# A change to a kernel

A Trainium2 kernel in raw Bass. Each change is traced through the code before it is run; then its result is given, and at the end why.

## The inputs

From the reference program:

~~~python
kernel_name = 'mk_flamingo_gated_d4_seqx_r8_8ae23c'
~~~

The reference program's inputs, by name, type and shape:

~~~text
x: float32 [128, 64, 128]
ctx_1024: float32 [128, 64, 128]
mask_BxS_ik0: int32 [128, 64]
mask_Bx1xSxS2_ik1: int32 [128, 1, 64, 64]
mask_BxS2_ik1: int32 [128, 64]
g_xattn: float32 [4]
g_ffn: float32 [4]
L0_xattn_igate_w: float32 [8, 384]
L0_xattn_igate_b: float32 [8]
L0_xattn_fgate_w: float32 [8, 384]
L0_xattn_fgate_b: float32 [8]
L0_xattn_norm_w: float32 [128]
L0_ffn_w1_w: float32 [512, 128]
L0_ffn_w1_s: float32 [512]
L0_ffn_w2_w: float32 [512, 128]
L0_ffn_w2_s: float32 [512]
L0_ffn_h1_w: float32 [512, 512]
L0_ffn_h1_s: float32 [512]
L0_ffn_h2_w: float32 [512, 512]
L0_ffn_h2_s: float32 [512]
L0_ffn_w3_w: float32 [128, 512]
L0_ffn_w3_s: float32 [128]
L1_xattn_wq: float32 [128, 128]
L1_xattn_bq: float32 [128]
L1_xattn_wk: float32 [128, 128]
L1_xattn_bk: float32 [128]
L1_xattn_wv: float32 [128, 128]
L1_xattn_bv: float32 [128]
L1_xattn_wo: float32 [128, 128]
L1_xattn_bo: float32 [128]
L1_ffn_w_gate: float32 [384, 128]
L1_ffn_w_up: float32 [384, 128]
L1_ffn_w_down: float32 [128, 384]
L2_xattn_W_out: float32 [128, 128]
L2_xattn_b_out: float32 [128]
L2_ffn_Wg: float32 [8, 128, 128]
L2_ffn_Wu: float32 [8, 128, 128]
L2_ffn_Wd: float32 [8, 128, 128]
L2_ffn_Wr: float32 [128, 8]
L2_ffn_temperature: float32 [1]
L3_xattn_Wq_w: float32 [128, 128]
L3_xattn_Wq_b: float32 [128]
L3_xattn_Wk_w: float32 [128, 128]
L3_xattn_Wk_b: float32 [128]
L3_ffn_wqkv: float32 [2, 128, 1536]
L3_ffn_q_scale: float32 [2, 64]
L3_ffn_k_scale: float32 [2, 64]
L3_ffn_wo: float32 [2, 512, 128]
L3_ffn_ln_g: float32 [2, 128]
L3_ffn_ln_b: float32 [2, 128]
L3_ffn_w1: float32 [2, 128, 682]
L3_ffn_b1: float32 [2, 682]
L3_ffn_w2: float32 [2, 341, 128]
L3_ffn_b2: float32 [2, 128]
~~~

## The kernel

This version passes the check below. Parts that the changes do not touch are left out, as marked.

~~~python
from contextlib import ExitStack
import numpy as np
import concourse.bass as bass
from concourse import mybir
F32 = mybir.dt.float32
BF16 = mybir.dt.bfloat16
I32 = mybir.dt.int32
I16 = mybir.dt.int16
ALU = mybir.AluOpType
ACT = mybir.ActivationFunctionType
AX = mybir.AxisListType.X
P = 128
S = 64
NB = 128
NT = NB * S // P
PAIRS = NT // 2
CH = 512
# ... lines 18 to 24 left out
class Stage:
# ... lines 26 to 34 left out
    def sb(self, name, shape, dt=F32):
        return self.stack.enter_context(self.nc.sbuf_tensor(f"{self.name}_{name}", list(shape), dt))
    def two(self, name, shape, dt=F32):
        return [self.sb(f"{name}{j}", shape, dt) for j in range(2)]
    def sem(self, name):
        self.sems.append(self.nc.alloc_semaphore(f"{self.name}_{name}"))
        return self.sems[-1]
    def counter(self, name, start=1):
        sem = self.sem(name)
# ... lines 44 to 47 left out
def at(it, j, lag, work, pairs=PAIRS):
    pair, j = it + (j + lag) // 2, (j + lag) % 2
    if not isinstance(pair, int) or 0 <= pair < pairs:
        work(pair, j)
def steps(eng, step, pairs=PAIRS):
    for it in (-1, 0):
# ... lines 54 to 58 left out
    for it in (pairs - 1, pairs):
# ... lines 60 to 63 left out
def done(it, j, back=0):
    return it * 4 + j + 1 + BEFORE - back
def ahead(it, j, more):
    later = done(it, j, -more)
    return min(later, NT + BEFORE) if isinstance(it, int) else later
def at4(it, j, lag, work, quads=QUADS):
    quad, j = it + (j + lag) // 4, (j + lag) % 4
    if not isinstance(quad, int) or 0 <= quad < quads:
        work(quad, j)
def steps4(eng, step, quads=QUADS):
    for it in (-1, 0):
# ... lines 75 to 79 left out
    for it in (quads - 1, quads):
# ... lines 81 to 86 left out
        loaded, filled = st.sem("loaded"), st.sem("filled")
# ... lines 88 to 120 left out
        step, rooted = st.sem("step"), st.sem("rooted")
# ... lines 122 to 140 left out
def normed(dve, m, dst, t, src=None):
    src = m.X if src is None else src
# ... lines 143 to 146 left out
def spread_heads(ap, w):
    return ap[:, :, None].broadcast_to([ap.shape[0], ap.shape[1], w])
def repeat_heads(ap, h):
    return ap[:, None, :].broadcast_to([ap.shape[0], h, ap.shape[1]])
def gated_memory(nc, m, d):
    H, W = 8, 16
# ... lines 153 to 160 left out
        bank = [m.A[j][:, 0:CH].rearrange("p (t k) -> p t k", t=TPC) for j in range(2)]
        sums = [m.B[j][:, 0:TPC * 2 * H].rearrange("p (t h) -> p t h", t=TPC) for j in range(2)]
# ... lines 163 to 186 left out
                def step(it, j):
                    at(it, j, 1, norm_x, CHUNK_PAIRS)
                    at(it, j, -2, add_bias, CHUNK_PAIRS)
# ... lines 190 to 208 left out
                def step(it, j):
                    at(it, j, 0, turn_x, CHUNK_PAIRS)
                    at(it, j, -1, gates, CHUNK_PAIRS)
# ... lines 212 to 218 left out
                def step(it, j):
                    at(it, j, 0, copy_x, CHUNK_PAIRS)
# ... lines 221 to 223 left out
        step, logged, cum = st.sem("step"), st.sem("logged"), st.sem("cum")
# ... lines 225 to 253 left out
        vd = st.two("vd", [P, 2, H // 2, 2, W + 1])
        dmat, cT = st.two("dmat", [P, H, S]), st.two("cT", [P, H // 2, P])
        top, low, den = st.two("top", [P, H]), st.two("low", [P, H]), st.two("den", [P, H])
# ... lines 257 to 261 left out
        ones_set = st.sem("ones_set")
# ... lines 263 to 305 left out
                    dve.tensor_reduce(top[j][:], z, AX, ALU.max).then_inc(e["max_done"][j], 1)
# ... lines 307 to 317 left out
                def outputs(it, j):
                    out = m.A[j][:, 0:H * (W + 1)].rearrange("p (h w) -> p h w", h=H)
                    dve.wait_ge(e["mixed"][j], past(it + 1))
                    dve.tensor_reduce(den[j][:], out[:, :, W:W + 1], AX, ALU.max, apply_absolute_value=True)\
                       .then_inc(e["den_abs"][j], 1)
                    dve.wait_ge(e["den_abs"][j], past(it + 1))
                    dve.wait_ge(e["floored"][j], past(it + 1))
                    dve.tensor_tensor(den[j][:], den[j][:], low[j][:], ALU.max).then_inc(e["den_max"][j], 1)
                    dve.wait_ge(e["den_max"][j], past(it + 1))
                    dve.tensor_scalar(den[j][:], den[j][:], 1e-6, None, ALU.add).then_inc(e["den_eps"][j], 1)
                    dve.wait_ge(e["den_eps"][j], past(it + 1))
                    dve.reciprocal(den[j][:], den[j][:]).then_inc(e["den_inv"][j], 1)
                    dve.wait_ge(e["den_inv"][j], past(it + 1))
                    dve.tensor_tensor(per_head(m.h[:, it * 2 + j, :], H, W), out[:, :, 0:W],
                                      spread_heads(den[j][:], W), ALU.mult).then_inc(e["h_done"][j], 1)
                def step(it, j):
                    at(it, j, -1, weigh)
                    at(it, j, 2, norm_x)
                    at(it, j, -2, outputs)
                    at(it, j, 0, shift)
# ... lines 338 to 354 left out
                def step(it, j):
                    at(it, j, -1, copy_c)
                    at(it, j, 1, copy_x)
                    at(it, j, 0, exps)
# ... lines 359 to 397 left out
                def step(it, j):
                    at(it, j, 0, decays)
                    at(it, j, 0, scores)
                    at(it, j, -1, turn_c)
                    at(it, j, 1, turn_x)
                    at(it, j, -1, mix)
# ... lines 404 to 408 left out
        loaded, scaled = st.sem("loaded"), st.sem("scaled")
# ... lines 410 to 423 left out
                    dve.tensor_reduce(mean[j][:], heads(chunk(it, j)), AX, ALU.add).then_inc(n["sums"][j], 1)
# ... lines 425 to 441 left out
                    dve.tensor_tensor(xs, xs, out[j][:], ALU.add).then_inc(n["added"][j], 1)
# ... lines 443 to 447 left out
                def step(it, j):
                    at(it, j, 0, variance, CHUNK_PAIRS)
                    at(it, j, 1, center, CHUNK_PAIRS)
                    at(it, j, 0, invert, CHUNK_PAIRS)
                    at(it, j, -2, update, CHUNK_PAIRS)
# ... lines 453 to 462 left out
                def step(it, j):
                    at(it, j, 0, root, CHUNK_PAIRS)
                    at(it, j, 1, square, CHUNK_PAIRS)
# ... lines 466 to 480 left out
        last = normed(dve, m, dst[:, t], first + t)
# ... lines 482 to 488 left out
        bank = [m.A[j][:, 0:CH].rearrange("p (t k) -> p t k", t=TPC) for j in range(2)]
# ... lines 490 to 506 left out
                def step(it, j):
                    at(it, j, 1, norm_x, CHUNK_PAIRS)
                    if router:
                        at(it, j, -2, keep, CHUNK_PAIRS)
# ... lines 511 to 525 left out
                def step(it, j):
                    at(it, j, 0, turn, CHUNK_PAIRS)
                    if router:
                        at(it, j, -1, route, CHUNK_PAIRS)
# ... lines 530 to 540 left out
                def step(it, j):
                    at(it, j, 0, copy_x, CHUNK_PAIRS)
# ... lines 543 to 555 left out
        last = dve.bn_stats(m.S6[:, first + k, :], m.X[:, first + k, :])
    return last
def l0_ffn(nc, m, d, own):
    F = 4
    xnT = own.enter_context(nc.sbuf_tensor("l0f_xnT", [P, NT, P], F32))
    sb = lambda n, shape: own.enter_context(nc.sbuf_tensor(f"l0f_{n}", shape, F32))
# ... lines 562 to 568 left out
    with Stage(nc, "l0f") as st:
# ... lines 570 to 573 left out
        down, scaled_y, added = st.sem2("down"), st.sem2("scaled_y"), st.sem2("added")
        banks = [m.A[0][:, 0:CH], m.A[0][:, CH:2 * CH], m.B[0][:, 0:CH], m.B[0][:, CH:2 * CH]], \
# ... lines 576 to 637 left out
def l2_ffn(nc, m, d, own):
    E = 8
# ... lines 640 to 642 left out
    mix = own.enter_context(nc.sbuf_tensor("l2f_mix", [P, NT, E], F32))
    temp = own.enter_context(nc.sbuf_tensor("l2f_temp", [P, 1], F32))
    lower_e = own.enter_context(nc.sbuf_tensor("l2f_lower_e", [P, E, E], F32))
    with Stage(nc, "l2f_in") as st:
        loaded = st.sem("loaded")
# ... lines 648 to 656 left out
    with Stage(nc, "route") as st:
        inh, w, fb, mask, dist = (st.sb(n, [P, NT, E]) for n in ("inh", "w", "fb", "mask", "dist"))
        above, equal = st.sb("above", [P, NT, E, E]), st.sb("equal", [P, NT, E, E])
        total, none, some = st.sb("total", [P, NT]), st.sb("none", [P, NT]), st.sb("some", [P, NT])
        flat = lambda x: x[:].rearrange("p t e -> p (t e)")
        step, exped = st.sem("step"), st.sem("exped")
# ... lines 663 to 711 left out
    with Stage(nc, "l2f") as st:
        gate, hid = st.two("gate", [P, 2, CH]), st.two("hid", [P, 2, CH])
        up, silued, hidden, down = (st.sem2(n) for n in ("up", "silued", "hidden", "down"))
        added = [st.counter(f"added{j}", TPC + 1) for j in range(2)]
        def used(experts):
            return (experts + 1) * TPC + 1
        bank = lambda j, e, n: (m.A, m.B)[e % 2][j][:, n * CH:n * CH + CH]
# ... lines 719 to 744 left out
                def step(it, e):
                    if exists(it):
                        expand(it, e, 0)
                    if exists(before(it, e)[0]):
                        contract(*before(it, e), 1)
                    if exists(it):
                        expand(it, e, 1)
                        contract(it, e, 0)
# ... lines 753 to 779 left out
                def step(it, e):
                    if exists(it):
                        multiply(it, e, 0)
                    if exists(before(it, e)[0]):
                        add(*before(it, e), 1)
                        if e == 0:
                            measure(it - 1, 1)
                    if exists(it):
                        multiply(it, e, 1)
                        add(it, e, 0)
                        if e == E - 1:
                            measure(it, 0)
                each_expert(dve, step)
def attention16(nc, m, d, name, projected, gate_at):
    H, W = 16, 8
    E, R = 4, 4
    G = H // 2
    NW = 2 * (W + 1)
    with Stage(nc, name) as st:
        wo, bo, shift_by = st.sb("wo", [P, P]), st.sb("bo", [1, P]), st.sb("shift_by", [P, P])
        head_of_4 = st.sb("head_of_4", [P, E])
        loads = [(wo[:], d[f"{name}_wo"]), (bo[:], d[f"{name}_bo"])]
# ... lines 802 to 816 left out
        vd = [st.sb(f"vd{j}", [P, 2, G, 2, W + 1]) for j in range(4)]
        prob, pT = st.two("prob", [P, H, S]), st.two("pT", [P, G, P])
        top, inv = st.two("top", [P, R, E]), st.two("inv", [P, H])
        o, oT = st.two("o", [P, P]), st.two("oT", [P, P])
        loaded, masked, ones_set, biased, seen = (st.sem(n) for n in ("loaded", "masked", "ones_set", "biased", "seen"))
# ... lines 822 to 833 left out
        if projected:
            turned_o, y_out = mixes[:, G * NW:G * NW + P], inputs[:, P:2 * P]
        else:
            turned_o, y_out = inputs[:, P:2 * P], inputs[:, 2 * P:3 * P]
        x_in, k_out, v_out = inputs[:, 0:P], inputs[:, P:2 * P], inputs[:, 2 * P:3 * P]
        n_masked = 2 + 7 * projected
        with nc.Block() as block:
# ... lines 841 to 853 left out
                def step(it, j):
                    at4(it, j, 4, load_ctx)
# ... lines 856 to 885 left out
                def step(it, j):
                    at4(it, j, 1, spread_k)
                    if not projected:
                        at4(it, j, 1, apart)
                    at4(it, j, 2, move_x)
                steps4(pool, step)
            @block.vector
            def _(dve):
# ... lines 894 to 904 left out
                def outputs(it, j):
                    dve.wait_ge(mixed, done(it, j))
                    dve.reciprocal(inv[j % 2][:], out[:, :, W]).then_inc(inverted, 1)
                    dve.wait_ge(inverted, done(it, j))
                    dve.wait_ge(o_turned, done(it, j, 2))
                    dve.tensor_tensor(per_head(o[j % 2][:], H, W), out[:, :, 0:W], spread_heads(inv[j % 2][:], W),
                                      ALU.mult).then_inc(o_done, 1)
# ... lines 912 to 931 left out
                if projected:
                    for b in range(2):
                        half = slice(b * S, b * S + S)
# ... lines 935 to 939 left out
                def step(it, j):
                    if projected:
                        at4(it, j, -4, update)
                    at4(it, j, 0, shift)
                    if not projected:
                        at4(it, j, -3, update)
                    at4(it, j, -2, outputs)
                    at4(it, j, -4 if projected else -3, measure)
                    at4(it, j, 3, norm_x)
                steps4(dve, step)
            @block.scalar
            def _(act):
                def copy_o(it, j):
# ... lines 953 to 957 left out
                def copy_p(it, j):
# ... lines 959 to 975 left out
                def exps(it, j):
                    by = scale[:, bass.ds(it * 4 + j, 1)] if projected else float(P) ** -0.5
# ... lines 978 to 990 left out
                def step(it, j):
                    at4(it, j, -3, copy_o)
                    if not projected:
                        at4(it, j, 2, set_q)
                    at4(it, j, -1, copy_p)
                    if projected:
                        at4(it, j, 2, copy_x)
                        at4(it, j, 2, set_k)
                        at4(it, j, 2, keep_v)
                    at4(it, j, 0, exps)
                    if projected:
                        at4(it, j, 2, set_q)
                steps4(act, step)
            @block.tensor
            def _(pe):
# ... lines 1006 to 1019 left out
                def turn_o(it, j):
                    pe.wait_ge(o_done, done(it, j))
                    if not projected:
                        pe.wait_ge(added, done(it, j, 1))
                        pe.wait_ge(q_set, ahead(it, j, 4))
                    pe.transpose(turned_o, o[j % 2][:], m.ident[:]).then_inc(o_turned, 1)
                def turn_p(it, j):
# ... lines 1027 to 1050 left out
                def mix(it, j):
# ... lines 1052 to 1073 left out
                def step(it, j):
                    at4(it, j, 0, scores)
                    at4(it, j, -3, turn_o)
                    if not projected:
                        at4(it, j, 2, turn_x)
                    at4(it, j, -1, turn_p)
                    if projected:
                        at4(it, j, 2, turn_x)
                        at4(it, j, 2, make_kv)
                    at4(it, j, -2, mix)
                    if projected:
                        at4(it, j, 2, project_q)
                    at4(it, j, -3, project_o)
# ... lines 1087 to 1091 left out
def l3_xattn(nc, m, d, own):
    with Stage(nc, "l3x") as st:
# ... lines 1094 to 1096 left out
        loads = [(wq, "l3x_wq"), (wk, "l3x_wk"), (bq, "l3x_bq"), (bk, "l3x_bk"), (raw, "l3x_mask")]
# ... lines 1098 to 1101 left out
        prob, pT = st.two("prob", [P, P]), st.two("pT", [P, P])
        top, total, inv = (st.two(n, [P, 1]) for n in ("top", "total", "inv"))
        loaded, masked, zeroed = st.sem("loaded"), st.sem("masked"), st.sem("zeroed")
# ... lines 1105 to 1110 left out
        with nc.Block() as block:
# ... lines 1112 to 1160 left out
                def step(it, j):
                    at(it, j, 2, norm_x)
                    at(it, j, -2, update)
                    at(it, j, -1, invert)
                    at(it, j, 0, weigh)
                    at(it, j, -2, measure)
                steps(dve, step)
            @block.scalar
            def _(act):
# ... lines 1170 to 1178 left out
                def exps(it, j):
# ... lines 1180 to 1187 left out
                def copy_p(it, j):
# ... lines 1189 to 1193 left out
                def step(it, j):
                    at(it, j, 1, set_qk)
                    at(it, j, -1, copy_p)
                    at(it, j, 2, copy_x)
                    at(it, j, 0, exps)
                steps(act, step)
            @block.tensor
            def _(pe):
# ... lines 1202 to 1205 left out
                def project(it, j):
# ... lines 1207 to 1217 left out
                def turn_p(it, j):
                    pe.wait_ge(exped[j], past(it + 1))
                    pe.transpose(m.B[j][:, CH:CH + P], prob[j][:], m.ident[:]).then_inc(p_turned[j], 1)
                def mix(it, j):
# ... lines 1222 to 1226 left out
                def step(it, j):
                    at(it, j, 1, project)
                    at(it, j, 0, scores)
                    at(it, j, -1, turn_p)
                    at(it, j, 2, turn_x)
                    at(it, j, -1, mix)
# ... lines 1233 to 1236 left out
        own_max, all_max, step = st.sem("own_max"), st.sem("all_max"), st.sem("step")
# ... lines 1238 to 1249 left out
def l1_ffn(nc, m, d, own):
    F = 3
    BLOCK = 32
    NBL = 3 * F * P // BLOCK
    sb = lambda n, s, dt=F32: own.enter_context(nc.sbuf_tensor("l1f_" + n, s, dt))
# ... lines 1255 to 1262 left out
    banks = [[r[j][:, h * CH:h * CH + CH] for r in (m.A, m.B) for h in range(2)] for j in range(2)]
    with Stage(nc, "l1f_w") as st:
        w, q = st.sb("w", [P, 3 * F * P]), st.sb("q", [P, 3 * F * P])
        big, inv = st.sb("big", [P, NBL]), st.sb("inv", [P, NBL])
        loaded, step, turned, ready = st.sem("loaded"), st.sem("step"), st.sem("turned"), st.sem("ready")
# ... lines 1268 to 1315 left out
    with Stage(nc, "l1f_x") as st:
# ... lines 1317 to 1319 left out
        bank = [m.A[j][:, 0:CH].rearrange("p (t k) -> p t k", t=TPC) for j in range(2)]
        with nc.Block() as block:
# ... lines 1322 to 1329 left out
                def step(it, j):
                    at(it, j, 1, norm_x, CHUNK_PAIRS)
                    at(it, j, 0, quantize, CHUNK_PAIRS)
# ... lines 1333 to 1341 left out
                def step(it, j):
                    at(it, j, 0, turn, CHUNK_PAIRS)
                steps(pe, step, CHUNK_PAIRS)
            @block.scalar
            def _(act):
# ... lines 1347 to 1350 left out
                def copy_x(it, j):
                    act.wait_ge(turned[j], past(it + 1))
                    act.copy(xT[:, bass.ds(it * 8 + 4 * j, TPC), :], bank[j]).then_inc(copied[j], 1)
                def step(it, j):
                    at(it, j, 1, scale_and_round, CHUNK_PAIRS)
                    at(it, j, 0, copy_x, CHUNK_PAIRS)
                steps(act, step, CHUNK_PAIRS)
    with Stage(nc, "l1f_ugmax") as st:
        made, seen = st.sem2("made"), st.sem2("seen")
        with nc.Block() as block:
            @block.tensor
            def _(pe):
                with pe.Fori(0, NCH) as it:
                    x = xT[:, bass.ds(it * TPC, TPC), :]
                    for o in range(F):
                        for n in range(2):
                            pe.wait_ge(seen[n], past(it * F))
                            pe.matmul(banks[n][o], wT[:, n * F + o], x, start=True, stop=True).then_inc(made[n], 1)
# ... lines 1369 to 1380 left out
    def done(c, o):
        return c * F + o + 1 + F
# ... lines 1383 to 1398 left out
    with Stage(nc, "l1f_ug") as st:
# ... lines 1400 to 1404 left out
        with nc.Block() as block:
            @block.tensor
            def _(pe):
                with pe.Fori(0, NCH) as it:
                    x = xT[:, bass.ds(it * TPC, TPC), :]
                    for o in range(F):
                        pe.wait_ge(gate_rounded, freed(it, o))
                        pe.matmul(banks[0][o], wT[:, o], x, start=True, stop=True)
                        pe.matmul(banks[1][o], wT[:, F + o], x, start=True, stop=True).then_inc(made, 1)
# ... lines 1414 to 1427 left out
                def step(c, o):
                    lagging(c, 0, round_both, o)
                    lagging(c, -1, sigmoid, o)
                each_chunk(act, step)
            @block.vector
            def _(dve):
                def keep(c, o, rounded_in, src, dst, kept):
                    dve.wait_ge(rounded_in, done(c, o))
                    dve.tensor_scalar(tokens(dst, o, c), src[:, o], -ROUND, 32767.0, ALU.add, ALU.min).then_inc(kept, 1)
# ... lines 1437 to 1452 left out
                def step(c, o):
                    lagging(c, 0, keep, o, gate_rounded, gr, gateq, gate_kept)
                    lagging(c, -1, round_sigmoid, o)
                    lagging(c, 0, keep, o, up_rounded, ur, upq, up_kept)
                    lagging(c, -1, clip_sigmoid, o)
                    lagging(c, -2, find, o)
                    lagging(c, -1, multiply_sigmoid, o)
# ... lines 1460 to 1470 left out
    def small(name, *ops):
        with Stage(nc, name) as st:
            step = st.sem("step")
# ... lines 1474 to 1503 left out
                def step(c, o):
                    lagging(c, 0, sigmoid, o)
                    lagging(c, -1, round_h, o)
# ... lines 1507 to 1532 left out
                def step(c, o):
                    lagging(c, 0, round_sigmoid, o)
                    lagging(c, -2, find, o)
                    lagging(c, 0, clip_sigmoid, o)
                    lagging(c, -1, multiply, o)
                    lagging(c, 0, multiply_sigmoid, o)
# ... lines 1539 to 1551 left out
    with Stage(nc, "l1f_down") as st:
        prod, oq = st.two("prod", [P, F, CH]), st.two("oq", [P, F, CH])
        multiplied, rounded, quantized, down, added = (
            st.sem2(n) for n in ("multiplied", "rounded", "quantized", "down", "added"))
        with nc.Block() as block:
            @block.vector
            def _(dve):
# ... lines 1559 to 1567 left out
                def update(it, j):
                    xs = m.X[:, bass.ds(it * 8 + 4 * j, TPC), :]
                    dve.wait_ge(down[j], past(it + 1))
                    dve.scalar_tensor_tensor(xs, banks[j][0].rearrange("p (t w) -> p t w", t=TPC), m.tanh_g[:, 5:6], xs,
                                             ALU.mult, ALU.add).then_inc(added[j], 1)
                    dve.wait_ge(added[j], past(it + 1))
                    for t in range(TPC):
                        dve.bn_stats(m.S6[:, it * 8 + 4 * j + t, :], m.X[:, it * 8 + 4 * j + t, :])
                def step(it, j):
                    at(it, j, 1, multiply, CHUNK_PAIRS)
                    at(it, j, 0, quantize, CHUNK_PAIRS)
                    at(it, j, -1, update, CHUNK_PAIRS)
# ... lines 1580 to 1588 left out
                def step(it, j):
                    at(it, j, 1, scale_and_round, CHUNK_PAIRS)
                steps(act, step, CHUNK_PAIRS)
            @block.tensor
            def _(pe):
                def contract(it, j):
                    pe.wait_ge(quantized[j], past(it + 1))
                    pe.wait_ge(added[j], past(it))
# ... lines 1597 to 1601 left out
                def step(it, j):
                    at(it, j, 0, contract, CHUNK_PAIRS)
                steps(pe, step, CHUNK_PAIRS)
HEADS3, W3 = 8, 64
INNER = HEADS3 * W3
HID3 = int(P * 4 * 2 / 3)
PARTS3 = [(n, min(P, HID3 - n)) for n in range(0, HID3, P)]
def local_attention(nc, m, d, y, layer):
    G = HEADS3 // 2
    with Stage(nc, f"la{layer}") as st:
        wq, wk, wv = (st.sb(n, [P, INNER]) for n in ("wq", "wk", "wv"))
        wo = st.sb("wo", [P, G, P])
# ... lines 1614 to 1649 stand in the diff
        lo, hi = slice(0, W3 // 2), slice(W3 // 2, W3)
        along = lambda w: sin[:, :, None, w].broadcast_to([P, 2, HEADS3, W3 // 2])
        with nc.Block() as block:
# ... lines 1653 to 1666 stand in the diff
            @block.scalar
            def _(act):
                def copy_qk(it, j):
                    act.wait_ge(qk_turned, done(it, j))
                    act.wait_ge(scored, done(it, j, 2))
                    act.copy(qkT[j % 2][:, 0].rearrange("p g q -> p (g q)"), keyed[:, 0:CH]).then_inc(q_copied, 1)
                    act.copy(qkT[j % 2][:, 1].rearrange("p g q -> p (g q)"), keyed[:, CH:2 * CH])\
                        .then_inc(qk_copied, 1)
                def root(it, j):
# ... lines 1676 to 1678 left out
                    act.wait_ge(logged, done(it, j))
                    act.activation(rlen[j % 2][:], rlen[j % 2][:], ACT.Exp, scale=-0.5).then_inc(rooted, 1)
                def copy_p(it, j):
                    act.wait_ge(p_turned, done(it, j))
# ... lines 1683 to 1699 stand in the diff
                    act.copy(hT[j][:], turned_h).then_inc(h_copied, 1)
                def squares(it, j):
                    act.wait_ge(qk_made, done(it, j))
# ... lines 1703 to 1713 stand in the diff
                    at4(it, j, 3, squares)
                    at4(it, j, 2, root)
                steps4(act, step)
            @block.vector
            def _(dve):
                def cosines(it, j):
                    dve.wait_ge(squared, done(it, j))
                    dve.wait_ge(scaled_qk, done(it, j, 2))
                    dve.tensor_tensor(heads(turned[j % 2][:]), made_heads,
                                      cos[:, :, None, :].broadcast_to([P, 2, HEADS3, W3]), ALU.mult)\
# ... lines 1724 to 1729 left out
                def lengths(it, j):
                    dve.wait_ge(squared, done(it, j))
                    dve.wait_ge(refined, done(it, j, 2))
                    dve.tensor_reduce(length[j % 2][:], sq[j % 2][:].rearrange("p n (h w) -> p (n h) w", h=HEADS3), AX,
                                      ALU.add).then_inc(summed, 1)
                def shift(it, j):
                    dve.wait_ge(scored, done(it, j))
                    dve.tensor_reduce(top[j % 2][:], sim, AX, ALU.max).then_inc(max_done, 1)
                    dve.wait_ge(max_done, done(it, j))
                    dve.wait_ge(p_turned, done(it, j, 2))
                    dve.tensor_tensor(prob[j % 2][:].rearrange("p g u k -> p u g k"), sim,
                                      top[j % 2][:, :, :, None].broadcast_to([P, 2, G, S]), ALU.subtract)\
                       .then_inc(shifted, 1)
                def add(it, j):
# ... lines 1744 to 1771 stand in the diff
                def refine(it, j):
                    x, r, e = length[j % 2][:], rlen[j % 2][:], error[j % 2][:]
                    pool.wait_ge(rooted, done(it, j))
                    pool.tensor_tensor(e, r, r, ALU.mult).then_inc(root_squared, 1)
# ... lines 1776 to 1778 left out
                    pool.sem_inc(lengths_seen, 1)
# ... lines 1780 to 1782 left out
                def scale(it, j):
# ... lines 1784 to 1787 left out
                    pool.tensor_tensor(by_head(scaled), by_head(turned), spread_heads(rlen[j % 2][:], W3), ALU.mult)\
# ... lines 1789 to 1792 left out
                    pool.tensor_tensor(turned[j % 2][:], turned[j % 2][:], sines[j % 2][:], ALU.add)\
                        .then_inc(rotated, 1)
                def floor(it, j):
                    pool.wait_ge(summed, done(it, j))
# ... lines 1797 to 1803 stand in the diff
                    at4(it, j, 2, floor)
                steps4(pool, step)
            @block.tensor
            def _(pe):
                def turn_qk(it, j):
                    pe.wait_ge(scaled_qk, done(it, j))
                    pe.wait_ge(v_kept, done(it, j))
                    pe.wait_ge(h_copied, ahead(it, j, 3))
                    for n in range(2):
                        for g in range(G):
                            last = pe.transpose(keyed[:, n * CH + g * P:n * CH + g * P + P],
# ... lines 1815 to 1837 stand in the diff
                    pe.matmul(banks(tried)[:, 1, 0:G * S], m.ident_bf[:], repeat_heads(m.causal_bf[:], G),
                              start=True, stop=False)
                    for g in range(G):
                        for b in range(2):
                            for u in range(2):
                                r, c = slice(u * S, u * S + S), slice(b * S, b * S + S)
                                last = pe.matmul(sim[c, u, g], qkT[j % 2][r, 0, g, c], qkT[j % 2][r, 1, g, c],
                                                 start=False, stop=(g == G - 1))
# ... lines 1846 to 1851 stand in the diff
                def turn_h(it, j):
                    pe.wait_ge(h_in[j], it * 48 + 48)
                    pe.wait_ge(qk_copied, done(it, j, 4))
                    pe.wait_ge(h_copied, done(it, j, 1))
                    pe.transpose(turned_h, hs[j][:], m.ident[:]).then_inc(h_turned, 1)
                def make_v(it, j):
                    pe.wait_ge(q_copied, done(it, j, 1))
                    for b in range(2):
                        for u in range(2):
                            last = pe.matmul(made_v[u * S:u * S + S, b * G * W3:(b + 1) * G * W3],
                                             hT[j][:, b * S:b * S + S],
                                             wv[:].rearrange("p (g u w) -> p g u w", g=G, u=2)[:, :, u],
                                             start=True, stop=True)
# ... lines 1865 to 1892 stand in the diff
        F = len(PARTS3)
        w1, w2 = st.sb("w1", [P, 2 * HID3]), st.sb("w2", [P, F, P])
        b1, b2 = st.sb("b1", [P, 2, F]), st.sb("b2", [1, P])
        lg, lb = st.sb("lg", [P, 1]), st.sb("lb", [P, 1])
        loads = [(w1, "l3f_w1"), (w2, "l3f_w2"), (b1, "l3f_b1"), (b2, "l3f_b2"), (lg, "l3f_lg"), (lb, "l3f_lb")]
        half_power = st.sb("half_power", [P, TPC])
        h, hT = st.two("h", [P, TPC, P]), st.two("hT", [P, CH])
        stats = st.two("stats", [P, TPC, 6])
        mean, delta, var, rstd = (st.two(n, [P, TPC]) for n in ("mean", "delta", "var", "rstd"))
        gate, hid = st.two("gate", [P, F, CH]), st.two("hid", [P, F, CH])
        loaded, ready = st.sem("loaded"), st.sem("ready")
        (moved, h_set, stat, parts, terms, aggregated, rooted, normed_h, turned, copied, up, gelued, hidden, down, added) = (
# ... lines 1905 to 1907 left out
        B0, B1 = [x[:, 0:CH] for x in m.B], [x[:, CH:2 * CH] for x in m.B]
        up_bank = lambda j, o: (A0, A1)[o % 2][j]
        gate_bank = lambda j, o: (B0, B1)[o % 2][j]
        with nc.Block() as block:
            @block.sync
            def _(sp):
                for tile, src in loads:
                    sp.dma_start(tile[:], d[src][layer]).then_inc(loaded, 16)
            @block.vector
            def _(dve):
# ... lines 1918 to 1954 left out
                def add(it, j):
                    dve.wait_ge(down[j], past(it + 1))
                    ty = y[:, bass.ds(it * 8 + 4 * j, TPC), :]
                    dve.tensor_tensor(ty, ty, A1[j].rearrange("p (t w) -> p t w", t=TPC), ALU.add)\
                       .then_inc(added[j], 1)
                dve.wait_ge(loaded, 16 * len(loads))
                def step(it, j):
                    at(it, j, -2, add, CHUNK_PAIRS)
                    at(it, j, 1, shift_in, CHUNK_PAIRS)
                    at(it, j, 1, moments, CHUNK_PAIRS)
                    at(it, j, 0, lambda it, j: products(it, j, (0,)), CHUNK_PAIRS)
                    at(it, j, 1, normalize, CHUNK_PAIRS)
                    at(it, j, 0, lambda it, j: products(it, j, range(1, F)), CHUNK_PAIRS)
                steps(dve, step, CHUNK_PAIRS)
            @block.gpsimd
            def _(pool):
                pool.memset(half_power[:], -0.5).then_inc(ready, 1)
                pool.wait_ge(ready, 1)
# ... lines 1973 to 1978 left out
            def _(act):
# ... lines 1980 to 1988 left out
                act.wait_ge(loaded, 16 * len(loads))
                def step(it, j):
                    at(it, j, 0, gelus, CHUNK_PAIRS)
                    at(it, j, 1, copy_h, CHUNK_PAIRS)
                steps(act, step, CHUNK_PAIRS)
            @block.tensor
            def _(pe):
# ... lines 1996 to 2004 left out
                def expand(it, j):
                    pe.wait_ge(copied[j], past(it + 1))
                    pe.wait_ge(added[j], past(it))
# ... lines 2008 to 2022 left out
                pe.wait_ge(loaded, 16 * len(loads))
                def step(it, j):
                    at(it, j, 1, move, CHUNK_PAIRS)
                    at(it, j, 0, expand, CHUNK_PAIRS)
                    at(it, j, 1, turn, CHUNK_PAIRS)
                    at(it, j, -1, contract, CHUNK_PAIRS)
# ... lines 2029 to 2038 left out
    for layer in range(2):
# ... lines 2040 to 2048 left out
class Memory:
    def __init__(self, nc, ctx):
        def sb(name, shape, dt=F32):
            return ctx.enter_context(nc.sbuf_tensor(name, list(shape), dt))
# ... lines 2053 to 2055 left out
        self.ident, self.ident_bf = sb("ident", [P, P]), sb("ident_bf", [P, P], BF16)
# ... lines 2057 to 2061 left out
        self.half = sb("half", [P, 2])
# ... lines 2063 to 2069 left out
        self.B = [ctx.enter_context(nc.psum_tensor(f"B{j}", [P, 1024], F32)) for j in range(2)]
def store(nc, m, d):
    with Stage(nc, "store") as st:
        stored = st.sem("stored")
# ... lines 2074 to 2089 left out
    sb = lambda n, s: own.enter_context(nc.sbuf_tensor(n, s, F32))
# ... lines 2091 to 2097 left out
    same = b[:, None] == b[None, :]
# ... lines 2099 to 2111 left out
def rotary_tables():
    f = np.float32
    half = np.arange(0, W3, 2, dtype=f)
# ... lines 2115 to 2120 left out
    cos, sin = np.cos(freqs), np.sin(freqs)
    sin[:, :W3 // 2] *= f(-1.0)
    both = lambda t: np.ascontiguousarray(np.tile(np.stack([t * scale, t / scale], axis=1), (2, 1, 1)).astype(f))
# ... lines 2124 to 2199 left out
~~~

## The check

Each version is built for the chip and then run in the instruction-level simulator with its race detector on. The run must end, and the outputs must be finite and agree with the reference within bounds. A version can fail by a data race, a semaphore race, a deadlock, NaN or inf, wrong values, a read of memory that it has not written, or a refusal by the build. The simulator fills memory that was never written with NaN and refuses most reads of bytes that still belong to an earlier tile.

## Change 1, to the kernel above

~~~diff
--- before.py
+++ after.py
@@ -1614,36 +1614,40 @@
         cos, sin = st.sb("cos", [P, 2, W3]), st.sb("sin", [P, 2, W3])
         by, by_swapped = st.sb("by", [P, 2, W3]), st.sb("by_swapped", [P, 2, W3])
         loads = [(wq, d["l3f_wq"][layer]), (wk, d["l3f_wk"][layer]), (wv, d["l3f_wv"][layer]),
-                 (wo, d["l3f_wo"][layer]), (cos, d["c_cos"]), (sin, d["c_sin"]), (by, d["l3f_scale"][layer]),
+                 (cos, d["c_cos"]), (sin, d["c_sin"]), (by, d["l3f_scale"][layer]),
                  (by_swapped, d["l3f_scale_swapped"][layer])]
+        loads = [(tile[:], src) for tile, src in loads]
+        for into in (slice(0, S), slice(S, P)):
+            other = slice(S - into.start, P - into.start)
+            loads += [(wo[into, 0:G:2], d["l3f_wo"][layer][into, 0:G:2]),
+                      (wo[into, 1:G:2], d["l3f_wo"][layer][other, 1:G:2])]
         hs, hT = ([st.sb(f"{n}{j}", [P, P]) for j in range(4)] for n in ("hs", "hT"))
         sq, scaled, turned, sines = (st.two(n, [P, 2, INNER]) for n in ("sq", "scaled", "turned", "sines"))
         length, rlen = st.two("length", [P, 2 * HEADS3]), st.two("rlen", [P, 2 * HEADS3])
         error = st.two("error", [P, 2 * HEADS3])
         qkT = st.two("qkT", [P, 2, G, P])
-        vd = [st.sb(f"vd{j}", [P, 2, G, W3 + 1]) for j in range(4)]
+        vd = [st.sb(f"vd{j}", [P, 2, G, W3]) for j in range(4)]
         prob, pT = st.two("prob", [P, G, 2, S]), st.two("pT", [P, G, P])
-        top, inv = st.two("top", [P, 2, G]), st.two("inv", [P, 2, G])
-        o, oT = st.two("o", [P, INNER]), st.two("oT", [P, G, P])
-        loaded, ready, ones_set, tiles_free, lengths_seen = (
-            st.sem(n) for n in ("loaded", "ready", "ones_set", "tiles_free", "lengths_seen"))
+        top, total, inv = st.two("top", [P, 2, G]), st.two("total", [P, HEADS3]), st.two("inv", [P, HEADS3])
+        oT = st.two("oT", [P, G, P])
+        loaded, ready, zeroed, tiles_free, lengths_seen = (
+            st.sem(n) for n in ("loaded", "ready", "zeroed", "tiles_free", "lengths_seen"))
         h_in = [st.sem(f"h_in{j}") for j in range(4)]
         (h_turned, h_copied, qk_made, squared, summed, floored, logged, rooted, root_squared, unit_made, factor_made,
          refined, scaled_qk, cosed, sined,
          rotated, qk_turned, q_copied, qk_copied, v_made, v_kept, scored, max_done, shifted, exped, p_turned, p_copied, mixed,
-         inverted, o_done, o_turned, o_copied, out_done, added) = (
+         totalled, inverted, evened, o_copied, out_done, added) = (
             st.counter(n, BEFORE) for n in (
                 "h_turned", "h_copied", "qk_made", "squared", "summed", "floored", "logged", "rooted",
                 "root_squared", "unit_made", "factor_made", "refined",
                 "scaled_qk", "cosed", "sined", "rotated", "qk_turned", "q_copied", "qk_copied", "v_made", "v_kept", "scored",
-                "max_done", "shifted", "exped", "p_turned", "p_copied", "mixed", "inverted", "o_done", "o_turned",
+                "max_done", "shifted", "exped", "p_turned", "p_copied", "mixed", "totalled", "inverted", "evened",
                 "o_copied", "out_done", "added"))
         made, keyed, tried, used = m.A[0], m.A[1], m.B[0], m.B[1]
         banks = lambda x: x[:].rearrange("p (u c) -> p u c", u=2)
         sim = banks(tried)[:, :, 0:G * S].rearrange("p u (g k) -> p u g k", g=G)
         turned_p = banks(tried)[:, :, G * S:CH]
-        out = banks(used)[:, :, 0:G * (W3 + 1)].rearrange("p u (g w) -> p u g w", g=G)
-        turned_o, projected = used[:, 0:CH], used[:, CH:CH + P]
+        out, projected = used[:, 0:CH].rearrange("p (g q) -> p g q", g=G), used[:, CH:CH + P]
         turned_h, made_v = keyed[:, CH:CH + P], keyed[:, 0:CH]
         heads = lambda x: x.rearrange("p n (h w) -> p n h w", h=HEADS3)
         made_heads = made[:].rearrange("p (n h w) -> p n h w", n=2, h=HEADS3)
@@ -1653,14 +1657,14 @@
             @block.sync
             def _(sp):
                 for tile, src in loads:
-                    sp.dma_start(tile[:], src).then_inc(loaded, 16)
+                    sp.dma_start(tile, src).then_inc(loaded, 16)
                 def shift_in(it, j):
                     t = it * 4 + j
                     sp.wait_ge(h_turned, done(it, j, 4))
                     sp.dma_start(hs[j][:, 0:S], y[:, t, 0:S]).then_inc(h_in[j], 16)
                     for b in range(0, P, S):
                         sp.dma_start(hs[j][b + 1:b + S, S:P], y[b:b + S - 1, t, S:P]).then_inc(h_in[j], 16)
-                sp.wait_ge(ones_set, 8)
+                sp.wait_ge(zeroed, 4)
                 def step(it, j):
                     at4(it, j, 4, shift_in)
                 steps4(sp, step)
@@ -1683,17 +1687,16 @@
                     act.wait_ge(mixed, done(it, j, 2))
                     act.copy(pT[j % 2][:].rearrange("p (n g) q -> p n (g q)", n=2), turned_p).then_inc(p_copied, 1)
                 def copy_o(it, j):
-                    act.wait_ge(o_turned, done(it, j))
+                    act.wait_ge(mixed, done(it, j))
                     act.wait_ge(out_done, done(it, j, 2))
-                    act.copy(oT[j % 2][:].rearrange("p g q -> p (g q)"), turned_o).then_inc(o_copied, 1)
+                    act.copy(oT[j % 2][:], out).then_inc(o_copied, 1)
                 def exps(it, j):
                     act.wait_ge(shifted, done(it, j))
                     act.activation(prob[j % 2][:], prob[j % 2][:], ACT.Exp, scale=8.0).then_inc(exped, 1)
                 def values(it, j):
                     act.wait_ge(v_made, done(it, j))
                     act.wait_ge(mixed, done(it, j, 4))
-                    act.copy(vd[j][:, :, :, 0:W3], made_v.rearrange("p (b g w) -> p b g w", b=2, g=G))\
-                       .then_inc(v_kept, 1)
+                    act.copy(vd[j][:].rearrange("p b g w -> p (b g w)"), made_v).then_inc(v_kept, 1)
                 def copy_h(it, j):
                     act.wait_ge(h_turned, done(it, j))
                     act.wait_ge(v_made, done(it, j, 4))
@@ -1703,11 +1706,10 @@
                     act.wait_ge(summed, done(it, j, 2))
                     act.activation(sq[j % 2][:].rearrange("p n c -> p (n c)"), made[:], ACT.Square).then_inc(squared, 1)
                 act.preload_act_table_set("natural_log_exp_and_others")
-                act.wait_ge(ones_set, 8)
                 def step(it, j):
                     at4(it, j, 0, copy_qk)
-                    at4(it, j, -1, copy_p)
-                    at4(it, j, -2, copy_o)
+                    at4(it, j, -2, copy_p)
+                    at4(it, j, -3, copy_o)
                     at4(it, j, 4, copy_h)
                     at4(it, j, 1, values)
                     at4(it, j, 0, exps)
@@ -1744,28 +1746,26 @@
                     t = it * 4 + j
                     dve.wait_ge(out_done, done(it, j))
                     dve.tensor_tensor(y[:, t, :], y[:, t, :], projected, ALU.add).then_inc(added, 1)
-                def outputs(it, j):
-                    dve.wait_ge(mixed, done(it, j))
-                    dve.reciprocal(inv[j % 2][:], out[:, :, :, W3]).then_inc(inverted, 1)
-                    dve.wait_ge(inverted, done(it, j))
-                    dve.wait_ge(o_turned, done(it, j, 2))
-                    dve.tensor_tensor(o[j % 2][:].rearrange("p (g u w) -> p u g w", g=G, u=2), out[:, :, :, 0:W3],
-                                      inv[j % 2][:, :, :, None].broadcast_to([P, 2, G, W3]), ALU.mult)\
-                       .then_inc(o_done, 1)
+                def totals(it, j):
+                    dve.wait_ge(exped, done(it, j))
+                    dve.tensor_reduce(total[j % 2][:], prob[j % 2][:].rearrange("p g u k -> p (g u) k"), AX, ALU.add)\
+                       .then_inc(totalled, 1)
+                    dve.wait_ge(totalled, done(it, j))
+                    dve.wait_ge(evened, done(it, j, 2))
+                    dve.reciprocal(inv[j % 2][:], total[j % 2][:]).then_inc(inverted, 1)
                 for j in range(4):
-                    dve.memset(hs[j][:], 0.0).then_inc(ones_set, 1)
-                    dve.memset(vd[j][:, :, :, W3:W3 + 1], 1.0).then_inc(ones_set, 1)
+                    dve.memset(hs[j][:], 0.0).then_inc(zeroed, 1)
                 dve.wait_ge(loaded, 16 * len(loads))
                 dve.scalar_tensor_tensor(cos[:], cos[:], 256.0, by[:], ALU.mult, ALU.mult).then_inc(ready, 1)
                 dve.scalar_tensor_tensor(sin[:], sin[:], 256.0, by_swapped[:], ALU.mult, ALU.mult).then_inc(ready, 1)
                 dve.wait_ge(ready, 2)
                 def step(it, j):
+                    at4(it, j, -1, totals)
                     at4(it, j, 2, cosines)
                     at4(it, j, 2, sine_terms)
                     at4(it, j, 0, shift)
-                    at4(it, j, -2, add)
+                    at4(it, j, -3, add)
                     at4(it, j, 2, lengths)
-                    at4(it, j, -1, outputs)
                 steps4(dve, step)
             @block.gpsimd
             def _(pool):
@@ -1797,7 +1797,12 @@
                     pool.sem_inc(lengths_seen, 1)
                     pool.tensor_scalar(length[j % 2][:], length[j % 2][:], 3e38, 1e-24, ALU.min, ALU.max)\
                         .then_inc(floored, 1)
-                def step(it, j):
+                def even(it, j):
+                    p = prob[j % 2][:].rearrange("p g u k -> p (g u) k")
+                    pool.wait_ge(inverted, done(it, j))
+                    pool.tensor_tensor(p, p, spread_heads(inv[j % 2][:], S), ALU.mult).then_inc(evened, 1)
+                def step(it, j):
+                    at4(it, j, -1, even)
                     at4(it, j, 1, refine)
                     at4(it, j, 1, scale)
                     at4(it, j, 2, rotate)
@@ -1815,23 +1820,20 @@
                                                 scaled[j % 2][:, n, g * P:g * P + P], m.ident[:])
                     last.then_inc(qk_turned, 1)
                 def turn_p(it, j):
-                    pe.wait_ge(exped, done(it, j))
+                    pe.wait_ge(evened, done(it, j))
+                    pe.wait_ge(shifted, ahead(it, j, 1))
                     for g in range(G):
                         last = pe.transpose(turned_p[:, g // 2, g % 2 * P:g % 2 * P + P],
                                             prob[j % 2][:, g].rearrange("p u k -> p (u k)"), m.ident[:])
                     last.then_inc(p_turned, 1)
-                def turn_o(it, j):
-                    pe.wait_ge(o_done, done(it, j))
-                    for g in range(G):
-                        last = pe.transpose(turned_o[:, g * P:g * P + P], o[j % 2][:, g * P:g * P + P], m.ident[:])
-                    last.then_inc(o_turned, 1)
                 def make_qk(it, j):
                     pe.wait_ge(h_copied, done(it, j))
                     pe.wait_ge(sined, done(it, j, 1))
                     pe.matmul(made[:, 0:CH], hT[j][:], wq[:], start=True, stop=True)
                     pe.matmul(made[:, CH:2 * CH], hT[j][:], wk[:], start=True, stop=True).then_inc(qk_made, 1)
                 def scores(it, j):
-                    pe.wait_ge(p_copied, done(it, j, 1))
+                    pe.wait_ge(p_copied, done(it, j, 2))
+                    pe.wait_ge(shifted, done(it, j, 1))
                     pe.matmul(banks(tried)[:, 0, 0:G * S], m.ident_bf[:], repeat_heads(m.causal_bf[:], G),
                               start=True, stop=False)
                     pe.wait_ge(qk_copied, done(it, j))
@@ -1846,6 +1848,7 @@
                     last.then_inc(scored, 1)
                 def project(it, j):
                     pe.wait_ge(o_copied, done(it, j))
+                    pe.wait_ge(added, done(it, j, 1))
                     for g in range(G):
                         last = pe.matmul(projected, oT[j % 2][:, g], wo[:, g], start=(g == 0), stop=(g == G - 1))
                     last.then_inc(out_done, 1)
@@ -1865,28 +1868,28 @@
                     last.then_inc(v_made, 1)
                 def mix(it, j):
                     pe.wait_ge(v_kept, done(it, j))
-                    pe.wait_ge(added, done(it, j, 1))
+                    pe.wait_ge(o_copied, done(it, j, 1))
                     pe.wait_ge(p_copied, done(it, j))
                     pe.sem_inc(tiles_free, 1)
-                    for g in range(G):
+                    for pair in range(G // 2):
                         for b in range(2):
-                            for u in range(2):
-                                r, c = slice(u * S, u * S + S), slice(b * S, b * S + S)
-                                last = pe.matmul(out[c, u, g], pT[j % 2][r, g, c], vd[j][r, b, g],
-                                                 start=True, stop=True)
+                            for g in (2 * pair, 2 * pair + 1):
+                                for u in range(2):
+                                    r, q = slice(u * S, u * S + S), slice(b * S, b * S + S)
+                                    half = (u + g) % 2
+                                    last = pe.matmul(out[half * S:half * S + S, g, q], vd[j][r, b, g],
+                                                     pT[j % 2][r, g, q], start=True, stop=True)
                     last.then_inc(mixed, 1)
                 pe.wait_ge(loaded, 16 * len(loads))
-                pe.wait_ge(ones_set, 8)
                 def step(it, j):
                     at4(it, j, 0, turn_qk)
-                    at4(it, j, -1, turn_p)
-                    at4(it, j, -2, turn_o)
+                    at4(it, j, -2, turn_p)
                     at4(it, j, 1, make_v)
                     at4(it, j, 4, turn_h)
                     at4(it, j, 0, scores)
-                    at4(it, j, -2, project)
+                    at4(it, j, -3, project)
                     at4(it, j, 3, make_qk)
-                    at4(it, j, -1, mix)
+                    at4(it, j, -2, mix)
                 steps4(pe, step)
 def gated_gelu(nc, m, d, y, layer):
     with Stage(nc, f"gg{layer}") as st:
~~~

### Trace

1. Hunks in order.
 - Loads: `wo` is split into four DMAs with halves swapped for odd g, and `loads` now holds APs. `vd` loses its ones column. `o` is gone, `total` and `inv` are [P, 8], and `ones_set` becomes `zeroed`. Counters `totalled` and `evened` replace `o_done` and `o_turned`.
 - PSUM: `out` is now B[1] bank 0 as [P, 4, 128]. `projected` stays in bank 1.
 - SP: waits `zeroed` 4.
 - ACT: `copy_o` reads `out`, `values` is flat, `copy_p` has lag -2 and `copy_o` lag -3.
 - DVE: `totals` replaces `outputs`, and `add` has lag -3.
 - Pool: `even` scales `prob` in place.
 - PE: `turn_p` waits `evened` and `shifted`. `scores`, `project` and `mix` have new waits. `mix` has swapped operands and both halves. `turn_o` is removed.

2. Loads. Seven whole tiles remain, plus four, so 11 transfers. Every reader waits `16 * len(loads)` = 176 on the same list. For `into` = 0:64, `other` = slice(64, 128); for `into` = 64:128, `other` = slice(0, 64). The four pieces cover `wo` fully, and partition steps sit in dim 0. Closed.

3. Does the new layout keep the arithmetic? `prob[:, g]` flattened is (u k), so `pT` has partition u*64+k and free index q. `vd[j][r, b, g]` is 64 keys by 64 channels of head (g, u), block b. The matmul gives lhsT.T @ rhs = [64 channels, 64 queries].
 - g=0: u=0 goes to half 0 and u=1 to half 1.
 - g=1: u=0 goes to half 1 and u=1 to half 0. `wo[0:64, 1]` holds source rows 64:128, which are the u=1 channels. This matches.
 - All (half, g, q) cells are written, so `copy_o` reads nothing stale. Each output has one start/stop matmul, so a cleared written-bit costs no accumulation.
 - `made_v` columns are b*256+g*64+w, the flat order of `vd`.

4. Normalisation. `total` follows (g u), as does the `prob` view in `even`, and `spread_heads(inv, 64)` is [P, 8, 64]. Dividing before the product equals dividing after it. The maximum was subtracted, so each sum includes a 1. `even` runs on GpSimd with SBUF operands only, which is legal. `totals` runs on VectorE over SBUF.

5. Order around `prob`, tile n. `shift` waits `p_turned` for n-2, then writes. `exps` waits `shifted`, and `totals` waits `exped`. `reciprocal` waits `totalled`, `even` waits `inverted`, and `turn_p` waits `evened`. Could the reduce of n overwrite `total` while the reciprocal of n-2 reads it? `exped(n)` follows `shifted(n)`, `p_turned(n-2)`, `evened(n-2)`, `inverted(n-2)`. Closed. `inv` is guarded by `evened` back 2.

6. B[0] banks, step n on PE: `turn_p(n-2)` comes before `scores(n)`.
 - `turn_p(n-2)` shares banks with `sim` of n-1. It waits `shifted` for n-1, which follows both DVE reads.
 - Is the old `turned_p` of n-3 read out? `mix(n-3)` in step n-1 waited `p_copied(n-3)`, and this holds in the tail too: `turn_p(NT-1)` follows `mix(NT-2)`.
 - `scores(n)` waits `p_copied` of n-2, so ACT is out of those banks. It also waits `shifted` of n-1, so DVE is out.
 - `copy_p(n-2)` against `shift(n)`: `shift` follows `scored(n)`, which follows `p_copied(n-2)`. `copy_p(n-1)` follows `p_turned(n-1)`, which waited `shifted(n)`.
 - Last tile: `ahead` clamps to NT+BEFORE, which is `shifted` of NT-1 and is reached.

7. B[1]. `mix(n-2)` waits `o_copied` of n-3 before touching bank 0. `project(n-3)` waits `added` of n-4 before bank 1. `add` reads bank 1 only. `copy_o` waits `mixed` and `out_done` back 2, which frees `oT`. `pT` is two deep and `copy_p` waits `mixed` back 2. `vd` is four deep: `values(n+1)` waits `mixed(n-3)`.

8. Two row tiles in one bank. Before, row tile u wrote bank u (`out[c, u, g]`). Now (g=0, u=1) from SBUF rows 64:128 writes partitions 64:128 of bank 0, and the next matmul (g=1, u=0) from rows 0:64 writes the same quadrants and bank at other columns. The Trainium skill's PSUM page says that on silicon two TensorE writes from different row tiles of one tiling mode into one bank × quadrant raise a collision. The same skill states that matmuls start and complete in program order, and bytes here are disjoint, so this is no byte overlap and no unordered cross-engine pair. Whether the simulator models concurrent row tiles within TensorE is not shown. This is an open risk, not a certainty.

9. Deadlock, steady step n.
 - PE `turn_p(n-2)` needs `evened(n-2)` (Pool step n-1) and `shifted(n-1)` (DVE step n-1).
 - Pool `even(n-2)` is first in its step and needs DVE `totals(n-2)`, first in DVE step n-1, which needs `exps(n-2)` from ACT step n-2.
 - PE `scores(n)` needs `copy_qk(n)` and `copy_p(n-2)`, the first two of ACT step n. Those need `turn_qk(n)` and `turn_p(n-2)`, both earlier on PE.
 - PE `project(n-3)` needs `copy_o(n-3)`, third on ACT, whose `mixed(n-3)` came in PE step n-1. `added(n-4)` is DVE step n-1.
 - ACT `copy_h(n+4)` needs `turn_h(n+4)` and `values(n+1)` needs `make_v(n+1)`. Both precede `scores(n)`.
 - `make_qk(n+3)` needs `sined(n+2)`, whose squares came in ACT step n-1. DVE `add(n-3)` needs `project(n-3)`, before `make_qk`. `cosines(n+2)` needs `scaled_qk(n)`, Pool step n-1. No cycle.
 - Prologue counters start at BEFORE. The largest lag back is -3, so tile NT-1 finishes at step NT+2, inside the two tail quads.

10. Removed waits. `ones_set` guarded the `vd` ones, now gone. On PE it also covered `hs`, which is reached through `h_in`, issued after SP waited `zeroed` 4. Four memsets each add 1. Did `turn_qk` rely on the old `p_copied` wait? It waits `v_kept(n)`, behind `q_copied(n-1)`, and `h_copied(n+3)`, behind `qk_copied(n-1)`. Closed. `qkT` is guarded by `scored` back 2. No engine waits on `tiles_free`; its increment per tile is unchanged.

11. SBUF shrinks: two `o` buffers of 2 KiB and the ones columns go, against 64 bytes of `total`. No space risk.

12. Weighing. Values, buffer rotations, cross-engine bank use and the wait graph all close. The riskiest new access is `mix` writing one bank × quadrant from two row tiles. TensorE's program-order completion and disjoint columns close it as a data overlap, but not as a silicon collision. If anything fails first, it would be reported as a bank conflict. The forecast is a pass, with that reservation.

Verdict before the run: it passes the check (chance of passing: 70 in 100).

### Result

The version failed with a data race.

~~~text
PsumBankConflict: PSUM bank conflict (core 0): PE WRITE(B1) and the earlier PE WRITE(B1) both use PSUM bank 6, partitions 64-95, and nothing orders them: the earlier instruction is PE instruction #9668 and engine PE is only synchronized with PE instructions through #9641. PSUM collision: two Tensor Engine matmuls from different row tiles (stationary operands at SBUF partitions 64 and 0, tiling mode 64x64) write the same PSUM bank quadrant (partitions 64-127 and 64-127) without ordering. The PE array runs different row tiles of one tiling mode concurrently; on trn2 this is NRT error 1004 (PSUM_COLLISION) at 4 or more fp32 columns per matmul and silently wrong sums at 1-2 columns.
Prior Instruction I-12569 :  PE Matmult out=[dt.float32@B1_set+65536:[[1024, 64], [1, 64]]] in=[dt.float32@la0_pT0_set+32768:[[512, 64], [1, 64]], dt.float32@la0_vd0_set+32768:[[512, 64], [1, 64]]] start_tensor_calc=True stop_tensor_calc=True tile_size=(64, 64) tile_position=(64, 64) 
Current Instruction I-12570 :  PE Matmult out=[dt.float32@B1_set+65664:[[1024, 64], [1, 64]]] in=[dt.float32@la0_pT0_set+128:[[512, 64], [1, 64]], dt.float32@la0_vd0_set+64:[[512, 64], [1, 64]]] start_tensor_calc=True stop_tensor_calc=True tile_size=(64, 64) tile_position=(0, 64) 
~~~

## Trying a fix

Step 8 found this: in `mix`, #9668 is (g=0, u=1), rows 64, and the matmul after it is (g=1, u=0), rows 0; `half = (u + g) % 2` sends both to partitions 64-127 of bank 6. Each row tile needs its own half, with `wo` unswapped to match.

~~~diff
--- before.py
+++ after.py
@@ -1618,8 +1618,5 @@
                  (by_swapped, d["l3f_scale_swapped"][layer])]
         loads = [(tile[:], src) for tile, src in loads]
-        for into in (slice(0, S), slice(S, P)):
-            other = slice(S - into.start, P - into.start)
-            loads += [(wo[into, 0:G:2], d["l3f_wo"][layer][into, 0:G:2]),
-                      (wo[into, 1:G:2], d["l3f_wo"][layer][other, 1:G:2])]
+        loads += [(wo[:], d["l3f_wo"][layer])]
         hs, hT = ([st.sb(f"{n}{j}", [P, P]) for j in range(4)] for n in ("hs", "hT"))
         sq, scaled, turned, sines = (st.two(n, [P, 2, INNER]) for n in ("sq", "scaled", "turned", "sines"))
@@ -1877,6 +1874,5 @@
                                 for u in range(2):
                                     r, q = slice(u * S, u * S + S), slice(b * S, b * S + S)
-                                    half = (u + g) % 2
-                                    last = pe.matmul(out[half * S:half * S + S, g, q], vd[j][r, b, g],
+                                    last = pe.matmul(out[r, g, q], vd[j][r, b, g],
                                                      pT[j % 2][r, g, q], start=True, stop=True)
                     last.then_inc(mixed, 1)
~~~

Row tile 0 now writes only partitions 0-63 and row tile 64 only 64-127, so no quadrant is shared. The unswapped `wo` rows match channels u*64+w for every g, and loads count 8, giving 128 everywhere. All cells of `out` are still written. The remaining risk is a second fault hidden behind this stop. A pass is more likely. Chance of passing: 80 in 100.

The patched version passed the check.

The pass confirms that no row tile meets the other in a quadrant in `mix`, and that no second fault stood behind the first in the check; it was not run on a chip. This cures the fault: `out[r, g, q]` ties each output half to its row tile. It gives up only the swapped halves and the split `wo` loads; the product without `turn_o` stays. The two hunks were tested only together.

## Why change 1 failed

The rule stands in the message and on the Trainium skill's PSUM page: two matmuls from different row tiles may not write one bank × quadrant concurrently, even at disjoint columns. Before the change `mix` wrote `out[c, u, g]`, where u chose the bank, so the row tiles never met in one. On a chip the failing form does harm, since the skill measured error 1004 at four or more fp32 columns, and these write 64.

The trace in hindsight. Step 8 found the very pair, then let it go: "same skill states that matmuls start and complete in program order, and bytes here are disjoint". Both statements are true, but neither lifts the rule that step 8 had just cited: the same PSUM page reports the collision between TensorE writes in spite of that order, and says that hazards go by bank × quadrant, not by address. Step 8 also left open whether the check models it, although the check names a race detector and step 8 had itself just cited the chip rule that these writes break.

Writing (row tile, bank, output half) for the four matmuls of one pair and block sets the breach out: (0, bank 0, 0), (1, bank 0, 1), (0, bank 0, 1), (1, bank 0, 0). In the earlier kernel the row tile equals the bank throughout, and in the patched version it equals the output half. Step 12 then ranked a certain breach as a reservation, and its "cross-engine bank use" was the wrong scope, since the conflict lies within PE.

To carry over. When matmuls that use only some of the array's rows, 64 here, get a new output layout, tabulate row tile, bank and output quadrant for each one. Two row tiles of one tiling mode meeting in one bank × quadrant with nothing ordering them is a fault, whatever the columns and despite PE queue order.
